# A change to a kernel

A Trainium2 kernel in Tile for eight cores. Each change is traced through the code before it is run; then its result is given, and at the end why.

## The inputs

From the reference program:

~~~python
kernel_name = 'mk_adaln_d1_jaxref_r4_f95c16'
~~~

The reference program's inputs, by name, type and shape, before any split over the cores:

~~~text
L0_attn_u: bfloat16 [1, 2048, 512]
L0_attn_in_proj_w: bfloat16 [2320, 512]
L0_attn_conv_w: bfloat16 [1280, 4]
L0_attn_conv_b: bfloat16 [1280]
L0_attn_dt_bias: bfloat16 [16]
L0_attn_A_log: bfloat16 [16]
L0_attn_D_skip: bfloat16 [16]
L0_attn_norm_w: bfloat16 [1024]
L0_attn_out_proj_w: bfloat16 [512, 1024]
L0_ffn_w_gate: bfloat16 [512, 2048]
L0_ffn_w_up: bfloat16 [512, 2048]
L0_ffn_w_down: bfloat16 [2048, 512]
L0_c: bfloat16 [1, 512]
L0_wmod: bfloat16 [512, 3072]
~~~

## The kernel

This version passes the check below. Lines that stand in the diff are not repeated here, as marked.

~~~python
import numpy as np
import concourse.bass as bass
import concourse.tile as tile
from concourse import mybir
import ml_dtypes
BF = mybir.dt.bfloat16
F32 = mybir.dt.float32
AF = mybir.ActivationFunctionType
OP = mybir.AluOpType
ALL = [list(range(8))]
def input_shard_spec():
    return {"L0_wmod": (None, ("core_a", "core_b", "hbm"))}
def _consts():
    i = np.arange(128)
    ident = np.eye(128)
    neg = np.where(i[None, :] < i[:, None], -1e30, 0.0)
    q, a = i // 16, i % 16
    mk = ((a[:, None] == a[None, :]) & (q[:, None] < q[None, :])).astype(np.float64)
    id3 = np.zeros((128, 16))
    for h in range(16):
        id3[[h, 64 + h, 96 + h], h] = 1.0
    tri = (i[:, None] <= i[None, :]).astype(np.float64)
    cb = np.concatenate([ident, tri, neg, mk, id3], axis=1).astype(ml_dtypes.bfloat16)
    aw = np.zeros((8, 8, 128), np.float32)
    for j in range(8):
        for r in range(8):
            aw[j, r] = ((q < j) & (j < r)).astype(np.float32)
    s3 = np.zeros((24, 8), np.float32)
    for r in range(8):
        s3[3 * r:3 * r + 3, r] = 1.0
    return cb, aw, s3
def kernel(tc, ins, outs):
    nc = tc.nc
    V, S, G, T, SP = nc.vector, nc.scalar, nc.gpsimd, nc.tensor, nc.sync
    u = ins["L0_attn_u"]
    w_in = ins["L0_attn_in_proj_w"]
    w_out = ins["L0_attn_out_proj_w"]
    out = outs[0]
    cbn, awn, s3n = _consts()
    cb_d = nc.inline_tensor(cbn, "const_bf")
    aw_d = nc.inline_tensor(awn, "const_aw")
    s3_d = nc.inline_tensor(s3n, "const_s3")
    nz_d = nc.inline_tensor(np.repeat((np.arange(8) != 0).astype(np.float32), 128).reshape(8, 128, 1), "const_nz")
    import contextlib
    es = contextlib.ExitStack()
    with es:
        cp = es.enter_context(tc.tile_pool(name="cp", bufs=1))
        ep_es = contextlib.ExitStack()
        ep = ep_es.enter_context(tc.tile_pool(name="ep", bufs=1, side="right"))
        pp = es.enter_context(tc.tile_pool(name="pp", bufs=6, space=bass.MemoryType.PSUM))
        pa = es.enter_context(tc.tile_pool(name="pa", bufs=2, space=bass.MemoryType.PSUM))
        def ps(dt=F32, n=512):
            return pp.tile([128, n], dt, tag="b", name="psb")
        def pacc():
            return pa.tile([128, 512], F32, tag="a", name="psa")
        es.enter_context(tc.manual_schedule())
        XTa = cp.tile([128, 8, 2, 128], BF, name="XTa")
        XTb = cp.tile([128, 8, 2, 128], BF, name="XTb")
        ZT = cp.tile([128, 8, 4, 128], BF, name="ZT")
        woT = cp.tile([128, 8, 512], BF, name="woT")
        mall = cp.tile([24, 384], F32, name="mall")
        dall = cp.tile([8, 16], F32, name="dall")
        Sx = cp.tile([128, 1024], BF, name="Sx")
        Pin = cp.tile([128, 1024], BF, name="Pin")
        every = cp.tile([128, 2, 8, 512], BF, name="every")
        cc = es.enter_context(tc.collective(
            replica_groups=ALL, sems=10,
            shared_outs=[t[:] for t in (XTa, XTb, ZT, woT, mall, dall, Sx, Pin, every)]))
        sem_i = [0]
        def bcast(dst, src, **pat):
            sem = cc.sems[sem_i[0]]
            sem_i[0] += 1
            inc = cc.remote_dma_broadcast_einops(dst, src, remote_sem=sem, **pat)
            cc.wait_inc(sem, inc, acquire=[dst])
        ccol = cp.tile([128, 4], BF, name="ccol")
        wm = cp.tile([128, 4, 384], BF, name="wm")
        cb = cp.tile([128, 528], BF, name="cb")
        ident, neg, mk, id3 = cb[:, 0:128], cb[:, 256:384], cb[:, 384:512], cb[:, 512:528]
        cwr = cp.tile([10, 512], BF, name="cwr")
        hv = cp.tile([128, 3, 16], BF, name="hv")
        wn = cp.tile([128, 4, 512], BF, name="wn")
        wnd = cp.tile([16, 512], BF, name="wnd")
        xm = cp.tile([128, 2, 512], BF, name="xm")
        xh = cp.tile([128, 512], BF, name="xh")
        nz = cp.tile([128, 1], F32, name="nz")
        s3 = cp.tile([24, 8], F32, name="s3")
        aw = cp.tile([8, 8, 128], F32, name="aw")
        cbr = cp.tile([1, 1280], BF, name="cbr")
        nw = cp.tile([128, 1], BF, name="nw")
        won = cp.tile([128, 4, 128], BF, name="won")
# ... lines 91 to 105 stand in the diff
        SP.dma_start(wn[:, 0, :], w_in[bass.ds(pid * 128 + 1024, 128), :])
        SP.dma_start(xm[:], u[0, bass.ds(pid * 256, 256), :].rearrange("(t p) d -> p t d", p=128))
        SP.dma_start(xh[0:3, :], u[0, bass.ds((pid * 256 + 2045) % 2048, 3), :])
        SP.dma_start(wn[:, 2:4, :], w_in[2048:2304, :].rearrange("(t p) k -> p t k", p=128))
        SP.dma_start(wnd[:], w_in[2304:2320, :])
        SP.dma_start(nz[:], nz_d[bass.ds(pid, 1), :, :].rearrange("a p o -> (a p) o"))
        SP.dma_start(wn[:, 1, :], w_in[bass.ds(pid * 128, 128), :])
        SP.dma_start(cbr[:], ins["L0_attn_conv_b"][:].unsqueeze(0))
# ... lines 114 to 119 stand in the diff
        V.memset(ones_bf[:], 1.0)
        dA3 = cp.tile([128, 2, 128], F32, name="dA3")
        V.memset(dA3[:], 0.0)
# ... lines 123 to 140 stand in the diff
        mrow = cp.tile([3, 384], F32, name="mrow")
        def w_transpose(src, m, dst, eng):
            p = ps(BF, 1024)
            for k in range(4):
                T.transpose(p[:, k * 128:k * 128 + m], src[:, k * 128:(k + 1) * 128], ident[0:m, 0:m])
            v = p[:, 0:512].rearrange("p (k m) -> p k m", k=4)[:, :, 0:m]
            if eng == 0:
                V.tensor_copy(dst, v)
            else:
                S.copy(dst, v)
        xTm = cp.tile([128, 4, 128], BF, name="xTm")
        zTm = cp.tile([128, 4, 128], BF, name="zTm")
        wTl = cp.tile([128, 4, 272], BF, name="wTl")
        S.copy(mrow[:], pm_[0:3, 0:384])
        bcast(mall[:], mrow[:], repeat="R p f -> S (R p) f")
# ... lines 156 to 174 stand in the diff
        xs = [xm[:, 0, :], xm[:, 1, :], xh[:]]
        mv = cp.tile([128, 3, 2], F32, name="l1mv")
        rs1 = cp.tile([128, 3], F32, name="l1rs")
        st = cp.tile([128, 3, 6], F32, name="l1st")
        xns = [cp.tile([128, 512], BF, name="xn%d" % i) for i in range(3)]
        for i in range(2):
            V.bn_stats(st[:, i, :], xs[i])
            V.bn_aggr(mv[:, i, :], st[:, i, :])
        rsqrt(rs1[:, 0:2], mv[:, 0:2, 1])
        V.bn_stats(st[:, 2, :], xs[2])
        V.bn_aggr(mv[:, 2, :], st[:, 2, :])
# ... lines 186 to 192 stand in the diff
        w_transpose(wn[:, 1, :], 128, zTm[:], 1)
# ... lines 194 to 199 stand in the diff
        mods = cp.tile([128, 24], F32, name="mods")
        modh = cp.tile([128, 8], F32, name="modh")
        ph = []
        for i in range(3):
            p = ps(BF, 1024)
            ph.append(p)
            for k in range(4):
                if i < 2:
                    T.transpose(p[:, k * 128:(k + 1) * 128], xns[i][:, k * 128:(k + 1) * 128], ident)
                else:
                    T.transpose(p[:, k * 4:k * 4 + 4], xns[i][0:4, k * 128:(k + 1) * 128], ident[0:4, 0:4])
        p = ps()
        p3 = p[:, 0:24].rearrange("p (r i) -> p r i", i=3)
        for i in range(3):
            T.matmul(p3[:, :, i], mall[:, i * 128:(i + 1) * 128], s3[:], start=True, stop=True)
        V.tensor_copy(mods[:], p[:, 0:24])
        sa, ca, ga = mods[:, 0:4], mods[:, 4:8], mods[:, 8:12]
        sb_, cb_, gb = mods[:, 12:16], mods[:, 16:20], mods[:, 20:24]
        V.tensor_scalar(ca, ca, 1.0, None, OP.add)
        for k in range(4):
            V.tensor_scalar(hT[:, k, 4:132], ph[0][:, k * 128:(k + 1) * 128], ca[:, k:k + 1], sa[:, k:k + 1], OP.mult, OP.add)
            S.activation(hT[:, k, 132:260], ph[1][:, k * 128:(k + 1) * 128], AF.Identity, bias=sa[:, k:k + 1], scale=ca[:, k:k + 1])
        V.tensor_scalar(modh[:], mods[:, 0:8], nz[:, 0:1], None, OP.mult)
        for k in range(4):
            V.tensor_scalar(hT[:, k, 1:4], ph[2][:, k * 4:k * 4 + 3], modh[:, 4 + k:5 + k], modh[:, k:k + 1], OP.mult, OP.add)
        pd = ps()
        for tt in range(2):
            for k in range(4):
                T.matmul(pd[:, tt * 16:tt * 16 + 16], hT[:, k, 4 + tt * 128:4 + (tt + 1) * 128],
                         wTl[:, k, 256:272], start=(k == 0), stop=(k == 3))
        dtr = cp.tile([128, 2, 16], F32, name="dtr")
        dt = cp.tile([128, 2, 16], F32, name="dt")
        tmp = cp.tile([128, 2, 16], F32, name="tmpdt")
        V.tensor_tensor(dtr[:], pd[:, 0:32].rearrange("p (t h) -> p t h", t=2),
                        hv[:, 0, :].unsqueeze(1).to_broadcast([128, 2, 16]), OP.add)
        V.scalar_tensor_tensor(tmp[:], dtr[:], -1.0, dtr[:], OP.mult, OP.min)
        S.activation(tmp[:], tmp[:], AF.Exp)
        S.activation(tmp[:], tmp[:], AF.Ln, bias=1.0)
        xbc = ep.tile([128, 10, 260], BF, name="xbc")
        def proj_xbc(t, eng):
            p = ps()
            for k in range(4):
                if t >= 8:
                    w = wTl[:, k, (t - 8) * 128:(t - 7) * 128]
                else:
                    w = (XTa, XTb)[k // 2][:, t, k % 2, :]
                T.matmul(p[:, 0:259], w, hT[:, k, 1:260], start=(k == 0), stop=(k == 3))
            if eng == 0:
                V.tensor_copy(xbc[:, t, 1:260], p[:, 0:259])
            else:
# ... lines 250 to 255 stand in the diff
        V.scalar_tensor_tensor(dA[:, 0:2], dt[:], -1.0, negA[:].unsqueeze(1).to_broadcast([128, 2, 16]), OP.mult, OP.mult)
# ... lines 257 to 262 stand in the diff
        pcs = ps()
        T.matmul(pcs[:, 0:256], dA3[:, 0, :], TRI, start=True, stop=True)
        T.matmul(pcs[:, 128:256], dA3[:, 1, :], TRI1, start=False, stop=True, skip_group_check=True)
        dtot = cp.tile([1, 16], F32, name="dtot")
        V.tensor_copy(dtot[:], pde[0:1, 32:48])
        bcast(dall[:], dtot[:], repeat="R p f -> S (R p) f")
        G.memset(wu[0:1, 0, 0:1], 0.0)
        SP.dma_start(wu[:], ins["L0_ffn_w_up"][:, :].rearrange("(k p) i -> p k i", p=128))
        cst = cp.tile([128, 3, 16], F32, name="cst")
        V.tensor_copy(cst[:], pde[:, 0:48].rearrange("p (t h) -> p t h", t=3))
        dec = cp.tile([128, 2, 16], F32, name="dec")
        V.tensor_tensor(dec[:], cst[:, 2:3].to_broadcast([128, 2, 16]), cst[:, 0:2], OP.subtract)
        lnd = cp.tile([128, 2, 16], F32, name="lnd")
        V.tensor_scalar(lnd[:], dt[:], 1e-30, None, OP.max)
        S.activation(dec[:], dec[:], AF.Exp)
        S.activation(lnd[:], lnd[:], AF.Ln)
        wdec = cp.tile([128, 2, 16], BF, name="wdec")
        V.tensor_tensor(wdec[:], dt[:], dec[:], OP.mult)
        V.tensor_tensor(lnd[:], lnd[:], cst[:, 0:2], OP.subtract)
        cs3 = cp.tile([128, 256], BF, name="cs3")
# ... lines 283 to 288 stand in the diff
            for k in range(4):
                T.matmul(p[:, 0:256], diag[:, t * 4 + k, :], xbc[:, t, 1 + k:257 + k], start=(k == 0), stop=(k == 3))
            S.activation(dst, p[:, 0:256], AF.Silu, bias=cbf[:, t - 8:t - 7])
        def conv_tm(ts, tt, dst):
            n = len(ts) * 128
            p = ps()
            T.matmul(p[:, 0:n], ones_bf[0:1, :], cbr[:, ts[0] * 128:ts[0] * 128 + n], start=True, stop=True)
            for i, t in enumerate(ts):
                for k in range(4):
                    o = 1 + k + tt * 128
                    T.matmul(p[:, i * 128:(i + 1) * 128], xbc[:, t, o:o + 128], diag[:, t * 4 + k, :],
                             start=False, stop=True, skip_group_check=True)
            S.activation(dst, p[:, 0:n], AF.Silu)
        BT = cp.tile([128, 256], BF, name="BT")
        CT = cp.tile([128, 256], BF, name="CT")
        Bt = cp.tile([128, 2, 128], BF, name="Bt")
        X = ep.tile([128, 2, 1024], BF, name="X")
        Xw = ep.tile([128, 2, 1024], BF, name="Xw")
# ... lines 307 to 325 stand in the diff
        V.tensor_copy(cbf[:], p[:, 0:2])
        def conv_x(half):
            for tt in range(2):
                xs_ = X[:, tt, half * 512:(half + 1) * 512]
                conv_tm(list(range(half * 4, half * 4 + 4)), tt, xs_)
                hs_ = slice(half * 8, half * 8 + 8)
                x3 = xs_.rearrange("p (h c) -> p h c", c=64)
                sl = slice(half * 512, (half + 1) * 512)
                V.tensor_tensor(Xw[:, tt, sl].rearrange("p (h c) -> p h c", c=64), x3, bc(wdec[:, tt, hs_], h=8), OP.mult)
                G.tensor_tensor(XD[:, tt, sl].rearrange("p (h c) -> p h c", c=64), x3, bc(hv[:, 2, hs_], h=8), OP.mult)
        def clip_gate(x, shape, nm):
            m = cp.tile(shape, F32, name=nm)
            V.scalar_tensor_tensor(m[:], x, -1.0, x, OP.mult, OP.max)
            V.tensor_scalar(m[:], m[:], 0.25, None, OP.max)
            s = cp.tile(shape, F32, name=nm + "s")
# ... lines 341 to 362 stand in the diff
                T.matmul(p[:, 0:256], ZT[:, t, k, :], hT[:, k, 4:260], start=(k == 0), stop=(k == 3))
            S.activation(sz[:, t, :], p[:, 0:256], AF.Silu)
        def state(half):
            p = ps()
            for tt in range(2):
                T.matmul(p[:], Bt[:, tt, :], Xw[:, tt, half * 512:(half + 1) * 512], start=(tt == 0), stop=(tt == 1))
            V.tensor_copy(Ssb[:, half * 512:(half + 1) * 512], p[:])
        state(0)
        conv_cm(8, BT[:])
        conv_cm(9, CT[:])
# ... lines 373 to 405 stand in the diff
        Wp = ep.tile([128, 16, 8, 16], BF, name="Wp")
        for e, E in ((0, V), (1, G)):
# ... lines 408 to 464 stand in the diff
            for j in range(8):
                h = half * 8 + j
# ... lines 467 to 497 stand in the diff
        rms = cp.tile([128, 2], F32, name="rms")
        x2 = cp.tile([128, 2, 512], F32, name="x2")
        hT2 = cp.tile([128, 4, 256], BF, name="hT2")
        mv2 = cp.tile([128, 2, 2], F32, name="l2mv")
        rs2 = cp.tile([128, 2], F32, name="l2rs")
        st2 = cp.tile([128, 2, 6], F32, name="l2st")
        po = [None, None]
        def y_tile(tt):
            tk = slice(tt * 128, (tt + 1) * 128)
            for b in range(2):
                p = ps()
                p3 = p[:].rearrange("p (c l) -> p c l", c=4)
                for c in range(4):
                    t = 4 * b + c
                    T.matmul(p3[:, c, :], Pin[:, t * 128:(t + 1) * 128], CT[:, tk], start=True, stop=True)
                yb = y[:, 4 * b:4 * b + 4, tk]
                V.tensor_tensor(yb, p3, Gz[:, 4 * b:4 * b + 4, tk], OP.mult)
                V.tensor_tensor(yb, yb, Ay[:, 4 * b:4 * b + 4, tk], OP.add)
                S.activation(y2[:, 4 * b:4 * b + 4, tk], yb, AF.Square)
        def o_tile(tt):
            tk = slice(tt * 128, (tt + 1) * 128)
            po[tt] = ps()
            for t in range(8):
                T.matmul(po[tt][:], y[:, t, tk], woT[:, t, :], start=(t == 0), stop=(t == 7))
            pm = ps()
            for t in range(8):
                T.matmul(pm[:, 0:1], y2[:, t, tk], ones_bf[:, 0:1], start=(t == 0), stop=(t == 7))
            rsqrt(rms[:, tt:tt + 1], pm[:, 0:1], scale=1.0 / 1024)
        def x2_tile(tt):
            V.scalar_tensor_tensor(x2[:, tt, :], po[tt][:], rms[:, tt:tt + 1], xm[:, tt, :], OP.mult, OP.add)
            V.bn_stats(st2[:, tt, :], x2[:, tt, :])
            V.bn_aggr(mv2[:, tt, :], st2[:, tt, :])
            rsqrt(rs2[:, tt:tt + 1], mv2[:, tt, 1:2])
            V.tensor_scalar(xns[tt][:], x2[:, tt, :], mv2[:, tt, 0:1], rs2[:, tt:tt + 1], OP.subtract, OP.mult)
        def h2_tile(tt):
            p = ps(BF, 1024)
            for k in range(4):
                T.transpose(p[:, k * 128:(k + 1) * 128], xns[tt][:, k * 128:(k + 1) * 128], ident)
            for k in range(4):
                d = hT2[:, k, tt * 128:(tt + 1) * 128]
                if k < 2:
                    V.tensor_scalar(d, p[:, k * 128:(k + 1) * 128], cb_[:, k:k + 1], sb_[:, k:k + 1], OP.mult, OP.add)
                else:
                    S.activation(d, p[:, k * 128:(k + 1) * 128], AF.Identity, bias=sb_[:, k:k + 1], scale=cb_[:, k:k + 1])
        y_tile(0)
        y_tile(1)
# ... lines 544 to 581 stand in the diff
            V.tensor_tensor(w[:, :, 0:4:3], w[:, :, 0:4:3], c3[:].unsqueeze(2).to_broadcast([128, n, 2, 128]), OP.add)
            V.tensor_tensor(w[:, :, 1:3], w[:, :, 1:3], c1[:, :, 0:3:2], OP.subtract)
            hv_ = hs[:, tt].rearrange("p (g j) l -> p g j l", j=4)
            for j, (op, thr) in enumerate([(OP.is_ge, 2.0), (OP.is_ge, 1.0), (OP.is_le, 0.0), (OP.is_le, 1.0)]):
                V.scalar_tensor_tensor(hv_[:, gs[0]:gs[0] + n, j], w[:, :, j], thr, h[:, :, j], op, OP.mult)
        def down(tt, gs, acc):
            for g in gs:
                for j in range(4):
                    i = g * 4 + j
                    T.matmul(acc[:], hs[:, tt, i, :], wd[:, i, :], start=(i == 0), stop=(i == 15))
        def finish(tt, acc):
            V.tensor_tensor(fo[:, tt, :], acc[:], gbr[:], OP.mult)
# ... lines 594 to 607 stand in the diff
        down(1, [3], acc[1])
        finish(1, acc[1])
~~~

## The check

Each version is built for the chip and then run in the instruction-level simulator with its race detector on. The run must end, and the outputs must be finite and agree with the reference within bounds. A version can fail by a data race, a semaphore race, a deadlock, NaN or inf, wrong values, a read of memory that it has not written, or a refusal by the build. The simulator fills memory that was never written with NaN and refuses most reads of bytes that still belong to an earlier tile. Tile gives a tile its slot at its first write; tiles of one tag take their slots in the order in which the code first writes them, while other ready work may be reordered; a deadlock over slots is found when the kernel is built.

## Change 1, to the kernel above

~~~diff
--- before.py
+++ after.py
@@ -91,15 +91,15 @@
         wg = cp.tile([128, 4, 2048], BF, name="wg")
         wu = cp.tile([128, 4, 2048], BF, name="wu")
         wd = cp.tile([128, 16, 512], BF, name="wd")
+        SP.dma_start(cb[:, 0:128], cb_d[:, 0:128])
+        S.dma_start(cwr[:], ins["L0_attn_conv_w"][:, :].rearrange("(t p) k -> t (p k)", p=128))
         S.dma_start(ccol[:], ins["L0_c"][0, :].rearrange("(k p) -> p k", p=128))
         S.dma_start(wm[:], ins["L0_wmod"][:, :].rearrange("(k p) n -> p k n", p=128))
-        S.dma_start(cwr[:], ins["L0_attn_conv_w"][:, :].rearrange("(t p) k -> t (p k)", p=128))
         S.preload_act_table_set("natural_log_exp_and_others")
-        G.dma_start(cb[:, 0:128], cb_d[:, 0:128])
         G.dma_start(s3[:], s3_d[:, :])
-        G.dma_start(cb[:, 128:528], cb_d[:, 128:528])
         G.dma_start(hv[:, 0, :], ins["L0_attn_dt_bias"][:].partition_broadcast(128))
         G.dma_start(hv[:, 1, :], ins["L0_attn_A_log"][:].partition_broadcast(128))
+        G.dma_start(cb[:, 128:528], cb_d[:, 128:528])
         G.dma_start(hv[:, 2, :], ins["L0_attn_D_skip"][:].partition_broadcast(128))
         pid = SP.partition_id()
         V.memset(xh[:], 0.0)
@@ -114,6 +114,8 @@
         SP.dma_start(won[:], w_out[:, bass.ds(pid * 128, 128)].rearrange("(t p) k -> p t k", p=128))
         SP.dma_start(nw[:], ins["L0_attn_norm_w"][bass.ds(pid * 128, 128)].unsqueeze(1))
         SP.dma_start(aw[:], aw_d[:, :, :])
+        wup = cp.tile([128, 512], BF, name="wup")
+        V.memset(wup[:], 0.0)
         epsc = cp.tile([128, 1], F32, name="epsc")
         V.memset(epsc[:], 1e-5)
         ones_bf = cp.tile([128, 128], BF, name="ones_bf")
@@ -123,18 +125,46 @@
         cf = ep.tile([128, 256], F32, name="cf")
         V.memset(cf[:, 128:256], 1.0)
         TRI, TRI1, ONES = cf[:, 0:256], cf[:, 0:128], cf[:, 128:256]
+        pw = pacc()
+        def warm(n):
+            for _ in range(n):
+                T.matmul(pw[:], wup[:, 0:128], wup[:], start=True, stop=True)
+        diag = ep.tile([128, 40, 128], BF, name="diag")
+        cwf = cp.tile([128, 10, 4], F32, name="cwf")
+        warm(5)
+        pcw = ps(BF, 1024)
+        for k in range(4):
+            T.transpose(pcw[:, k * 10:k * 10 + 10], cwr[:, k:512:4], ident[0:10, 0:10])
+        V.tensor_copy(cwf[:].rearrange("p t k -> p k t"), pcw[:, 0:40].rearrange("p (k t) -> p k t", k=4))
+        def mk_diag(i0, i1, eng=0):
+            for i in range(i0, i1):
+                w = cwf[:, i // 4, i % 4:i % 4 + 1]
+                if eng == 0:
+                    V.tensor_scalar(diag[:, i, :], ident, w, None, OP.mult)
+                else:
+                    S.activation(diag[:, i, :], ident, AF.Copy, scale=w)
         ce = cp.tile([128, 4], F32, name="ce")
         S.activation(ce[:], ccol[:], AF.Exp, scale=-1.0)
+        mk_diag(0, 9, 1)
         V.tensor_scalar(ce[:], ce[:], 1.0, None, OP.add)
+        mk_diag(32, 33)
         V.reciprocal(ce[:], ce[:])
+        mk_diag(33, 34)
         scf = cp.tile([128, 4], F32, name="scf")
         sc = cp.tile([128, 4, 3], BF, name="sc")
         V.tensor_tensor(scf[:], ccol[:], ce[:], OP.mult)
+        mk_diag(34, 35)
         V.tensor_copy(sc[:, :, 0], scf[:])
+        mk_diag(35, 36)
         V.tensor_tensor(scf[:], scf[:], sc[:, :, 0], OP.subtract)
+        mk_diag(36, 37)
         V.tensor_copy(sc[:, :, 1], scf[:])
+        mk_diag(37, 38)
         V.tensor_tensor(scf[:], scf[:], sc[:, :, 1], OP.subtract)
+        mk_diag(38, 39)
         V.tensor_copy(sc[:, :, 2], scf[:])
+        mk_diag(39, 40)
+        warm(3)
         pm_ = ps()
         for k in range(4):
             T.matmul(pm_[0:3, 0:384], sc[:, k, :], wm[:, k, :], start=(k == 0), stop=(k == 3))
@@ -156,19 +186,6 @@
         w_transpose(wn[:, 0, :], 128, xTm[:], 1)
         bcast(XTa[:], xTm[:, 0:2, :], repeat="R p k c -> S p R k c")
         bcast(XTb[:], xTm[:, 2:4, :], repeat="R p k c -> S p R k c")
-        diag = ep.tile([128, 40, 128], BF, name="diag")
-        cwf = cp.tile([128, 10, 4], F32, name="cwf")
-        pcw = ps(BF, 1024)
-        for k in range(4):
-            T.transpose(pcw[:, k * 10:k * 10 + 10], cwr[:, k:512:4], ident[0:10, 0:10])
-        V.tensor_copy(cwf[:].rearrange("p t k -> p k t"), pcw[:, 0:40].rearrange("p (k t) -> p k t", k=4))
-        def mk_diag(t0, t1, eng=0):
-            for t in range(t0, t1):
-                for k in range(4):
-                    if eng == 0:
-                        V.tensor_scalar(diag[:, t * 4 + k, :], ident, cwf[:, t, k:k + 1], None, OP.mult)
-                    else:
-                        S.activation(diag[:, t * 4 + k, :], ident, AF.Copy, scale=cwf[:, t, k:k + 1])
         def rsqrt(dst, src, scale=1.0):
             S.activation(dst, src, AF.Ln, bias=epsc[:, 0:1], scale=scale)
             S.activation(dst, dst, AF.Exp, scale=-0.5)
@@ -186,7 +203,6 @@
         rsqrt(rs1[:, 2:3], mv[:, 2:3, 1])
         for i in range(3):
             V.tensor_scalar(xns[i][:], xs[i], mv[:, i, 0:1], rs1[:, i:i + 1], OP.subtract, OP.mult)
-        mk_diag(8, 9, 1)
         w_transpose(wn[:, 2, :], 128, wTl[:, :, 0:128], 1)
         w_transpose(wn[:, 3, :], 128, wTl[:, :, 128:256], 0)
         w_transpose(wnd[:], 16, wTl[:, :, 256:272], 0)
@@ -194,6 +210,8 @@
         bcast(ZT[:], zTm[:], repeat="R p k c -> S p R k c")
         G.memset(wg[0:1, 0, 0:1], 0.0)
         SP.dma_start(wg[:], ins["L0_ffn_w_gate"][:, :].rearrange("(k p) i -> p k i", p=128))
+        mk_diag(9, 13, 1)
+        mk_diag(13, 16)
         negA = cp.tile([128, 16], F32, name="negA")
         S.activation(negA[:], hv[:, 1, :], AF.Exp)
         hT = ep.tile([128, 4, 260], BF, name="hT")
@@ -250,6 +268,7 @@
                 S.copy(xbc[:, t, 1:260], p[:, 0:259])
         proj_xbc(8, 1)
         proj_xbc(9, 1)
+        proj_xbc(0, 1)
         V.tensor_copy(TRI1, cb[:, 128:256])
         V.scalar_tensor_tensor(dt[:], dtr[:], 0.0, tmp[:], OP.max, OP.add)
         dA = cp.tile([128, 3, 16], F32, name="dA")
@@ -257,6 +276,7 @@
         V.tensor_tensor(dA[:, 2], dA[:, 0], dA[:, 1], OP.add)
         for o in (0, 64, 96):
             V.tensor_copy(dA3[:, :, o:o + 16], dA[:, 0:2])
+        proj_xbc(1, 0)
         pde = ps()
         T.matmul(pde[:, 0:32], TRI1, dA[:, 0:2].rearrange("p t h -> p (t h)"), start=True, stop=True)
         T.matmul(pde[:, 16:48].rearrange("p (t h) -> p t h", t=2), ONES, dA[:, 0:3:2], start=False, stop=True, skip_group_check=True)
@@ -283,6 +303,10 @@
         r1 = cp.tile([128, 256], F32, name="r1")
         ecs = cp.tile([16, 256], BF, name="ecs")
         S.activation(ecs[:], pcs[0:16, 0:256], AF.Exp)
+        V.tensor_copy(cs3[:], pcs[:, 0:256])
+        V.tensor_tensor(r1[:], pcs[:, 0:256], cs3[:], OP.subtract)
+        V.tensor_copy(cs3[64:128, :], r1[64:128, :])
+        V.tensor_tensor(cs3[96:128, :], r1[96:128, :], cs3[96:128, :], OP.subtract)
         cbf = cp.tile([128, 2], F32, name="cbf")
         def conv_cm(t, dst):
             p = ps()
@@ -307,19 +331,74 @@
         XD = ep.tile([128, 2, 1024], BF, name="XD")
         def bc(a, n=64, h=16):
             return a.unsqueeze(2).to_broadcast([128, h, n])
-        mk_diag(0, 2)
-        proj_xbc(0, 0)
-        proj_xbc(1, 0)
-        mk_diag(2, 4)
+        M0 = ep.tile([128, 16, 256], BF, name="M0")
+        M1 = ep.tile([128, 16, 128], BF, name="M1")
+        CBs = cp.tile([128, 384], BF, name="CBs")
+        sz = ep.tile([128, 8, 256], BF, name="sz")
+        sel2 = cp.tile([16, 8, 128], BF, name="sel2")
+        def sel(h):
+            return id3[:, h:h + 1].to_broadcast([128, 128])
+        def seg0(i):
+            p = ps()
+            p3 = p[:].rearrange("p (h l) -> p h l", h=2)
+            for j in range(2):
+                T.matmul(p3[:, j, :], sel(2 * i + j), cs3[:], start=(j == 0), stop=True, skip_group_check=True)
+            T.matmul(p3[:, :, 0:128], ident, neg.unsqueeze(1).to_broadcast([128, 2, 128]), start=False, stop=True, skip_group_check=True)
+            for j in range(2):
+                h = 2 * i + j
+                S.activation(M0[:, h, :], p3[:, j, :], AF.Exp, bias=lnd[:, 0, h:h + 1])
+            V.tensor_tensor(M0[:, 2 * i:2 * i + 2, :], M0[:, 2 * i:2 * i + 2, :],
+                            CBs[:, 0:256].unsqueeze(1).to_broadcast([128, 2, 256]), OP.mult)
+        def seg1(i):
+            p = ps()
+            p3 = p[:].rearrange("p (h l) -> p h l", h=4)
+            for j in range(4):
+                T.matmul(p3[:, j, :], sel(4 * i + j), cs3[:, 128:256], start=(j == 0), stop=True, skip_group_check=True)
+            T.matmul(p3, ident, neg.unsqueeze(1).to_broadcast([128, 4, 128]), start=False, stop=True, skip_group_check=True)
+            for j in range(4):
+                h = 4 * i + j
+                S.activation(M1[:, h, :], p3[:, j, :], AF.Exp, bias=lnd[:, 1, h:h + 1])
+        Ay = cp.tile([128, 8, 256], BF, name="Ay")
+        Gz = cp.tile([128, 8, 256], BF, name="Gz")
+        def ydiag(b):
+            p = ps()
+            p3 = p[:].rearrange("p (c l) -> p c l", c=2)
+            for c in range(2):
+                t = 2 * b + c
+                for tt in range(2):
+                    T.matmul(p3[:, c, tt * 128:(tt + 1) * 128], XD[:, tt, t * 128:(t + 1) * 128], ident,
+                             start=(c == 0 and tt == 0), stop=True, skip_group_check=True)
+            for c in range(2):
+                for e in range(2):
+                    h = 4 * b + 2 * c + e
+                    T.matmul(p3[e * 64:e * 64 + 64, c, :], X[:, 0, h * 64:h * 64 + 64], M0[:, h, :],
+                             start=False, stop=True, skip_group_check=True)
+                    T.matmul(p3[e * 64:e * 64 + 64, c, 128:256], X[:, 1, h * 64:h * 64 + 64], M1[:, h, :],
+                             start=False, stop=True, skip_group_check=True)
+            V.tensor_tensor(Ay[:, 2 * b:2 * b + 2, :], p3, sz[:, 2 * b:2 * b + 2, :], OP.mult)
+        def gz(b):
+            p = ps()
+            p3 = p[:].rearrange("p (c l) -> p c l", c=2)
+            for c in range(2):
+                t = 2 * b + c
+                T.matmul(p3[:, c, :], sel2[:, t, :], ecs[:], start=True, stop=True)
+            V.tensor_tensor(Gz[:, 2 * b:2 * b + 2, :], p3, sz[:, 2 * b:2 * b + 2, :], OP.mult)
         proj_xbc(2, 0)
-        mk_diag(4, 6, 1)
         proj_xbc(3, 0)
-        mk_diag(6, 8)
-        mk_diag(9, 10, 1)
+        mk_diag(16, 22)
+        proj_xbc(4, 0)
+        seg1(0)
+        mk_diag(22, 27)
+        proj_xbc(5, 0)
+        seg1(1)
+        mk_diag(27, 32)
+        proj_xbc(6, 0)
+        seg1(2)
+        proj_xbc(7, 0)
+        seg1(3)
+        S.preload_act_table_set("silu_and_others")
         for tt in range(2):
             conv_tm([8], tt, Bt[:, tt, :])
-        proj_xbc(4, 0)
-        proj_xbc(5, 0)
         p = ps()
         for i in range(2):
             T.matmul(p[:, i:i + 1], cbr[0:1, 1024 + i * 128:1152 + i * 128], ones_bf[0:1, 0:1], start=True, stop=True)
@@ -341,22 +420,24 @@
             V.tensor_scalar(s[:], x, 0.0, 2.0, OP.is_ge, OP.mult)
             V.scalar_tensor_tensor(m[:], s[:], -1.0, m[:], OP.add, OP.mult)
             return m
-        conv_x(0)
-        proj_xbc(6, 0)
-        proj_xbc(7, 0)
         gac = clip_gate(ga, [128, 4], "gac")
         for t in range(4):
             V.tensor_scalar(won[:, t, :], won[:, t, :], gac[:, t:t + 1], None, OP.mult)
         nwf = cp.tile([128, 1], F32, name="nwf")
         V.tensor_copy(nwf[:], nw[:])
+        conv_x(0)
         wom = cp.tile([128, 512], BF, name="wom")
         p = ps(BF, 1024)
         for t in range(4):
             T.transpose(p[:, t * 128:(t + 1) * 128], won[:, t, :], ident)
         V.tensor_scalar(wom[:], p[:, 0:512], nwf[:, 0:1], None, OP.mult)
+        V.tensor_scalar(cb_, cb_, 1.0, None, OP.add)
+        gbc = clip_gate(gb, [128, 4], "gbc")
+        gbB = cp.tile([128, 4, 128], BF, name="gbB")
+        V.tensor_copy(gbB[:], gbc[:].unsqueeze(2).to_broadcast([128, 4, 128]))
+        V.tensor_copy(sel2[:].rearrange("p t (a b) -> p (t a) b", a=2), ident[0:16, 0:16].unsqueeze(2).to_broadcast([16, 16, 64]))
         conv_x(1)
         Ssb = cp.tile([128, 1024], BF, name="Ssb")
-        sz = ep.tile([128, 8, 256], BF, name="sz")
         def zproj(t):
             p = ps()
             for k in range(4):
@@ -373,33 +454,25 @@
         state(1)
         bcast(Sx[:], Ssb[:], rearrange="R (S a) f -> S (R a) f")
         bcast(woT[:], wom[:], repeat="R p f -> S p R f")
-        CBs = cp.tile([128, 384], BF, name="CBs")
-        for t in range(4):
+        for t in range(2):
             zproj(t)
-        V.tensor_copy(cs3[:], pcs[:, 0:256])
-        V.tensor_tensor(r1[:], pcs[:, 0:256], cs3[:], OP.subtract)
-        V.tensor_copy(cs3[64:128, :], r1[64:128, :])
-        V.tensor_tensor(cs3[96:128, :], r1[96:128, :], cs3[96:128, :], OP.subtract)
         p = ps()
         T.matmul(p[:, 0:256], BT[:, 0:128], CT[:], start=True, stop=True)
         T.matmul(p[:, 256:384], BT[:, 128:256], CT[:, 128:256], start=True, stop=True)
         V.tensor_copy(CBs[:], p[:, 0:384])
+        V.tensor_tensor(M1[:], M1[:], CBs[:, 256:384].unsqueeze(1).to_broadcast([128, 16, 128]), OP.mult)
+        for t in range(2, 5):
+            zproj(t)
         pl = ps()
         for r in range(8):
             T.matmul(pl[:, r * 16:r * 16 + 16], aw[:, r, :], dall[:], start=True, stop=True)
-        sel2 = cp.tile([16, 8, 128], BF, name="sel2")
-        V.tensor_copy(sel2[:].rearrange("p t (a b) -> p (t a) b", a=2), ident[0:16, 0:16].unsqueeze(2).to_broadcast([16, 16, 64]))
-        for t in range(4, 8):
-            zproj(t)
-        V.tensor_scalar(cb_, cb_, 1.0, None, OP.add)
-        gbc = clip_gate(gb, [128, 4], "gbc")
-        gbB = cp.tile([128, 4, 128], BF, name="gbB")
-        V.tensor_copy(gbB[:], gbc[:].unsqueeze(2).to_broadcast([128, 4, 128]))
         p = ps()
         for k in range(4):
             T.matmul(p[:, k * 128:(k + 1) * 128], gbB[:, k, :], ident, start=True, stop=True)
         gbr = cp.tile([128, 512], F32, name="gbr")
         V.tensor_copy(gbr[:], p[:])
+        for t in range(5, 8):
+            zproj(t)
         S.preload_act_table_set("natural_log_exp_and_others")
         coef = cp.tile([128, 8, 16], BF, name="coef")
         S.activation(coef[:], pl[:, 0:128].rearrange("p (r h) -> p r h", r=8), AF.Exp)
@@ -408,57 +481,6 @@
             hh = slice(e * 8, e * 8 + 8)
             E.tensor_tensor(Wp[:, hh], coef[:].rearrange("p r h -> p h r")[:, hh].unsqueeze(3).to_broadcast([128, 8, 8, 16]),
                             mk.rearrange("p (r a) -> p r a", r=8).unsqueeze(1).to_broadcast([128, 8, 8, 16]), OP.mult)
-        M0 = ep.tile([128, 16, 256], BF, name="M0")
-        M1 = ep.tile([128, 16, 128], BF, name="M1")
-        def sel(h):
-            return id3[:, h:h + 1].to_broadcast([128, 128])
-        def seg0(i):
-            p = ps()
-            p3 = p[:].rearrange("p (h l) -> p h l", h=2)
-            for j in range(2):
-                T.matmul(p3[:, j, :], sel(2 * i + j), cs3[:], start=(j == 0), stop=True, skip_group_check=True)
-            T.matmul(p3[:, :, 0:128], ident, neg.unsqueeze(1).to_broadcast([128, 2, 128]), start=False, stop=True, skip_group_check=True)
-            for j in range(2):
-                h = 2 * i + j
-                S.activation(M0[:, h, :], p3[:, j, :], AF.Exp, bias=lnd[:, 0, h:h + 1])
-            V.tensor_tensor(M0[:, 2 * i:2 * i + 2, :], M0[:, 2 * i:2 * i + 2, :],
-                            CBs[:, 0:256].unsqueeze(1).to_broadcast([128, 2, 256]), OP.mult)
-        def seg1(i):
-            p = ps()
-            p3 = p[:].rearrange("p (h l) -> p h l", h=4)
-            for j in range(4):
-                T.matmul(p3[:, j, :], sel(4 * i + j), cs3[:, 128:256], start=(j == 0), stop=True, skip_group_check=True)
-            T.matmul(p3, ident, neg.unsqueeze(1).to_broadcast([128, 4, 128]), start=False, stop=True, skip_group_check=True)
-            for j in range(4):
-                h = 4 * i + j
-                S.activation(M1[:, h, :], p3[:, j, :], AF.Exp, bias=lnd[:, 1, h:h + 1])
-            V.tensor_tensor(M1[:, 4 * i:4 * i + 4, :], M1[:, 4 * i:4 * i + 4, :],
-                            CBs[:, 256:384].unsqueeze(1).to_broadcast([128, 4, 128]), OP.mult)
-        Ay = cp.tile([128, 8, 256], BF, name="Ay")
-        Gz = cp.tile([128, 8, 256], BF, name="Gz")
-        def ydiag(b):
-            p = ps()
-            p3 = p[:].rearrange("p (c l) -> p c l", c=2)
-            for c in range(2):
-                t = 2 * b + c
-                for tt in range(2):
-                    T.matmul(p3[:, c, tt * 128:(tt + 1) * 128], XD[:, tt, t * 128:(t + 1) * 128], ident,
-                             start=(c == 0 and tt == 0), stop=True, skip_group_check=True)
-            for c in range(2):
-                for e in range(2):
-                    h = 4 * b + 2 * c + e
-                    T.matmul(p3[e * 64:e * 64 + 64, c, :], X[:, 0, h * 64:h * 64 + 64], M0[:, h, :],
-                             start=False, stop=True, skip_group_check=True)
-                    T.matmul(p3[e * 64:e * 64 + 64, c, 128:256], X[:, 1, h * 64:h * 64 + 64], M1[:, h, :],
-                             start=False, stop=True, skip_group_check=True)
-            V.tensor_tensor(Ay[:, 2 * b:2 * b + 2, :], p3, sz[:, 2 * b:2 * b + 2, :], OP.mult)
-        def gz(b):
-            p = ps()
-            p3 = p[:].rearrange("p (c l) -> p c l", c=2)
-            for c in range(2):
-                t = 2 * b + c
-                T.matmul(p3[:, c, :], sel2[:, t, :], ecs[:], start=True, stop=True)
-            V.tensor_tensor(Gz[:, 2 * b:2 * b + 2, :], p3, sz[:, 2 * b:2 * b + 2, :], OP.mult)
         Pb = Ssb
         def prefix(half):
             p = ps()
@@ -467,31 +489,27 @@
                 T.matmul(p[:, j * 64:(j + 1) * 64], Wp[:, h, :, :].rearrange("p r a -> p (r a)"),
                          Sx[:, h * 64:(h + 1) * 64], start=True, stop=True, skip_group_check=True)
             V.tensor_copy(Pb[:, half * 512:(half + 1) * 512], p[:])
+        seg0(0)
+        seg0(1)
         gz(0)
         gz(1)
-        seg0(0)
-        seg0(1)
+        seg0(2)
         prefix(0)
-        gz(2)
-        seg1(0)
+        seg0(3)
         prefix(1)
         bcast(Pin[:], Pb[:], rearrange="R (S a) f -> S (R a) f")
         G.memset(wd[0:1, 0, 0:1], 0.0)
         SP.dma_start(wd[:].rearrange("p (g j) d -> p g j d", j=4),
                      ins["L0_ffn_w_down"][:, :].rearrange("(g p j) d -> p g j d", p=128, j=4))
+        ydiag(0)
+        seg0(4)
+        gz(2)
+        seg0(5)
+        ydiag(1)
+        seg0(6)
         gz(3)
-        seg0(2)
-        ydiag(0)
-        seg0(3)
-        seg1(1)
-        seg0(4)
-        ydiag(1)
-        seg0(5)
-        seg1(2)
-        seg0(6)
+        seg0(7)
         ydiag(2)
-        seg0(7)
-        seg1(3)
         ydiag(3)
         y = cp.tile([128, 8, 256], BF, name="y")
         y2 = sz
@@ -544,38 +562,44 @@
         o_tile(0)
         x2_tile(0)
         o_tile(1)
+        warm(4)
         h2_tile(0)
-        x2_tile(1)
-        h2_tile(1)
         ep_es.close()
         wk = es.enter_context(tc.tile_pool(name="wk", bufs=2, side="right", reuse_waits="tile"))
         lp = es.enter_context(tc.tile_pool(name="lp", bufs=1, side="right", reuse_waits="tile"))
         hs = lp.tile([128, 2, 16, 128], BF, name="hs")
         fin = lp.tile([128, 2, 512], BF, name="fin")
         fo = lp.tile([128, 2, 512], F32, name="fo")
-        def gate_up(tt, gs):
+        def gu_mm(tt, g):
+            tk = slice(tt * 128, (tt + 1) * 128)
+            r = []
+            for w in (wg, wu):
+                p = ps()
+                for j in range(4):
+                    c0 = g * 512 + j
+                    for k in range(4):
+                        T.matmul(p[:, j * 128:(j + 1) * 128], w[:, k, c0:c0 + 509:4], hT2[:, k, tk],
+                                 start=(k == 0), stop=(k == 3))
+                r.append(p[:].rearrange("p (j l) -> p j l", j=4))
+            return r
+        def select(tt, gs, pgu):
             n = len(gs)
-            tk = slice(tt * 128, (tt + 1) * 128)
+            E2 = G if n == 2 else V
             h = wk.tile([128, n, 4, 128], BF, name="h%d" % n)
             sg = wk.tile([128, n, 4, 128], BF, name="sg%d" % n)
-            for i, g in enumerate(gs):
-                pg, pu = ps(), ps()
-                for (p, w) in ((pg, wg), (pu, wu)):
-                    for j in range(4):
-                        c0 = g * 512 + j
-                        for k in range(4):
-                            T.matmul(p[:, j * 128:(j + 1) * 128], w[:, k, c0:c0 + 509:4], hT2[:, k, tk],
-                                     start=(k == 0), stop=(k == 3))
-                S.activation(sg[:, i], pg[:].rearrange("p (j l) -> p j l", j=4), AF.Silu)
-                V.tensor_tensor(h[:, i], pu[:].rearrange("p (j l) -> p j l", j=4), sg[:, i], OP.mult)
+            ub = wk.tile([128, n, 4, 128], BF, name="ub%d" % n)
             a = sg
-            S.activation(a[:], h[:], AF.Abs)
+            for i in range(n):
+                S.activation(sg[:, i], pgu[i][0], AF.Silu)
+                S.copy(ub[:, i], pgu[i][1])
+                V.tensor_tensor(h[:, i], ub[:, i], sg[:, i], OP.mult)
+                S.activation(a[:, i], h[:, i], AF.Abs)
             c1 = wk.tile([128, n, 3, 128], BF, name="c1%d" % n)
             c2 = wk.tile([128, n, 2, 128], BF, name="c2%d" % n)
             c3 = wk.tile([128, n, 128], BF, name="c3%d" % n)
             V.tensor_tensor(c1[:], a[:, :, 0:3], a[:, :, 1:4], OP.is_ge)
-            V.tensor_tensor(c2[:], a[:, :, 0:2], a[:, :, 2:4], OP.is_ge)
-            V.tensor_tensor(c3[:], a[:, :, 0], a[:, :, 3], OP.is_ge)
+            E2.tensor_tensor(c2[:], a[:, :, 0:2], a[:, :, 2:4], OP.is_ge)
+            E2.tensor_tensor(c3[:], a[:, :, 0], a[:, :, 3], OP.is_ge)
             w = wk.tile([128, n, 4, 128], BF, name="w%d" % n)
             V.tensor_tensor(w[:, :, 0:2], c1[:, :, 0:2], c2[:], OP.add)
             V.tensor_tensor(w[:, :, 2:4], c1[:, :, 1:3], c2[:], OP.add)
@@ -594,14 +618,19 @@
             V.tensor_tensor(fin[:, tt, :], fo[:, tt, :], x2[:, tt, :], OP.add)
             bcast(every[:, tt], fin[:, tt, :], repeat="R p f -> S p R f")
             SP.dma_start(out[0, :, :].rearrange("(r t p) d -> t p r d", r=8, p=128)[tt], every[:, tt])
+        def gate_up(tt, gs):
+            select(tt, gs, [gu_mm(tt, g) for g in gs])
         acc = [pacc(), pacc()]
-        gate_up(0, [0, 1])
+        p0 = gu_mm(0, 0)
+        x2_tile(1)
+        h2_tile(1)
+        select(0, [0, 1], [p0, gu_mm(0, 1)])
         gate_up(0, [2, 3])
         down(0, [0, 1], acc[0])
         gate_up(1, [0, 1])
         down(0, [2, 3], acc[0])
+        gate_up(1, [2])
         finish(0, acc[0])
-        gate_up(1, [2])
         gate_up(1, [3])
         down(1, [0, 1], acc[1])
         down(1, [2], acc[1])
~~~

### Trace

1. Hunks, in order.
- Loads: `cb[:, 0:128]` moves to SP, `cwr` moves up, `cb[:, 128:528]` comes later.
- New `wup` (cp, [128,512] bf16) and its memset.
- New `pw = pacc()` (tag "a") with `warm`; `diag`, `cwf` and `pcw` move up; `mk_diag` now takes flat indices and is spread around.
- The `cs3`/`r1` chain, which reads `pcs`, moves up next to `ecs`.
- `proj_xbc` calls move earlier; `seg1` moves before the state work, and its multiply by `CBs` becomes one operation on `M1`.
- `cb_`, `gbc`, `gbB`, `sel2`, the `zproj` calls and the `seg0`/`gz`/`ydiag` calls are reordered.
- The tail splits `gate_up` into `gu_mm` and `select`, adds `ub`, puts some compares on GpSimd, and delays `x2_tile(1)`, `h2_tile(1)` and `finish(0)`.

2. Early loads. `pcw` transposes read `cwr` and `ident[0:10, 0:10]`, both loaded by code that stands above. Of `cb`, `mk_diag` reads only `ident`, columns 0:128, loaded by SP. `neg`, `mk`, `id3` and the triangle copy come from columns 128:528, still loaded by GpSimd before any use. Every writer precedes its reader under the same tile, so Tile emits the waits.

3. Is `diag` complete under the flat index? Calls: 0–8 and 9–12 on ScalarE, 13–15, 16–21, 22–26, 27–31 and 32–39 on VectorE. That is 40 entries, each once. For i=0 the scalar is `cwf[:, 0, 0:1]`, for i=22 it is `cwf[:, 5, 2:3]`, for i=39 it is `cwf[:, 9, 3:4]`, matching the reader `diag[:, t * 4 + k, :]`. `conv_tm([8])` needs 32–35, `conv_x(0)` 0–15, `conv_x(1)` 16–31, `conv_cm(9)` 36–39; all are written earlier in the code.

4. Tag "a" has two slots and now three tiles: `pw`, `acc[0]`, `acc[1]`. Could `acc[1]` wait for ever? `pw` is written by `warm(5)`, `warm(3)` and last by `warm(4)` after `o_tile(1)`. `acc[0]` is first written in `down(0, [0, 1], acc[0])` and `acc[1]` in `down(1, [0, 1], acc[1])`, both later on TensorE. The last accessor of `pw` is a TensorE matmul ahead of them, so its slot comes free. No reader of `pw` exists; `wup` is zeroed first, so no NaN enters.

5. Tag "b", six banks. `pcs` is now read to the end before the `seg1` calls, so pressure falls there. The three `ph` overlap the mods tile and then `pd` as before; `proj_xbc(0, 1)` and `proj_xbc(1, 0)` are each drained by a copy that follows at once. At the tail: `gu_mm(0, 0)` holds 2 and `po[1]` holds 1, making 3; `x2_tile(1)` frees `po[1]`, `h2_tile(1)` takes 1, then `gu_mm(0, 1)` takes 2, giving at most 5. `gate_up(0, [2, 3])` takes 4 while the earlier `select` drains 4; the third and fourth wait for ScalarE reads `S.activation(sg[:, i], pgu[i][0], AF.Silu)` and `S.copy(ub[:, i], pgu[i][1])` already issued. Those reads, and what stands ahead of them on ScalarE, need only work written earlier in the code. No cycle.

6. SBUF, in bytes per partition, with tiles padded to 32. Shared tiles: 46656. Loads from `ccol` to `won`: 21248; `wg`, `wu`, `wd`: 49152; running 117056. `wup`, `epsc`, `ones_bf`, `dA3`: 2336. `cwf` through `wTl`: 6016. Layer-norm tiles: 3232. `negA`, mods, dt and cs group, `cbf`: 3424. `BT`, `CT`, `Bt`, `CBs`, `sel2`, `Ay`, `Gz`: 12544. Gates, `nwf`, `wom`, `gbB`, `Ssb`, `gbr`, `coef`: 6560. `y` through `st2`: 10400. cp is 161568.
ep: 1024 + 10240 + 2080 + 5216 + 3×4096 + 8192 + 4096 + 4096 + 4096 = 51328. Sum 212896. The Trainium skill's SBUF page gives about 208 KiB usable, 212992 bytes. It fits with 96 bytes left; a further small reservation by the builder cannot be seen on these lines.

7. Right side after `ep_es.close()`. wk for n=2: 2048×4 + 1536 + 1024 + 512 = 11264; n=1: 5632; two bufs make 33792. lp is 14336. Together 48128, below 51328, so `ub` does not raise the peak. `x2_tile(1)` and `h2_tile(1)` after the close touch `x2`, `xm`, `xns`, `hT2`, all cp; `y2` (that is `sz`, in ep) was last read in `o_tile(1)`.

8. Does `seg1` read anything too early? It needs `cs3`, finished by the moved four VectorE lines; `lnd`, finished by its subtract; `ident`, `id3`, `neg`. The later `V.tensor_tensor(M1[:], M1[:], CBs[:, 256:384]...)` covers 16 heads once, after `CBs` is copied, before `ydiag(0)`. For `M0`, `ydiag(b)` needs heads 4b..4b+3, so seg0(2b) and seg0(2b+1): pairs (0,1), (2,3), (4,5), (6,7) all precede their `ydiag`.

9. Once-only updates. `cb_` gets 1.0 once, before `h2_tile`. `zproj` covers 0–1, 2–4, 5–7; `ydiag` and `gz` come later. `sel2` is written before `gz(0)`.

10. Broadcasts: `mall`, `XTa`, `XTb`, `ZT`, `dall`, `Sx`, `woT`, `Pin`, and two of `every` make 10, equal to `sems=10`, each with its own semaphore. `finish(0)` moves but remains before `finish(1)`.

11. New operands in `select`. ScalarE copies PSUM to `ub`; VectorE multiplies SBUF operands. GpSimd compares read `a` and write `c2`, `c3`, all SBUF, so the no-PSUM rule for GpSimd holds. `a = sg`: `Abs` overwrites `sg[:, i]` after VectorE read it, and Tile tracks that write-after-read. Rounding the up-projection to bf16 adds one rounding before an `h` that is bf16 already; a close ranking could flip rarely, small against a tolerance for bf16.

12. Table sets. `silu_and_others` is preloaded after the last `seg1` Exp; the Trainium skill does not list that name, though it follows the naming of the others. Silu work follows until the exp set is loaded again.

13. Weighing: no certain fault was found. The riskiest new access is the third tag "a" tile, closed by `warm(4)` preceding `down(1, [0, 1], acc[1])`. The thinnest margin is the 96 bytes of step 6, a possible build refusal. The forecast is a pass.

Verdict before the run: it passes the check (chance of passing: 77 in 100).

### Result

The version was refused by the build.

~~~text
AssertionError: tensor_tensor on nc.gpsimd: is_ge with in0 dt.bfloat16, in1 dt.bfloat16 and out dt.bfloat16 has no Pool-engine datapath: with a floating-point out the Pool engine runs only pow, or add, subtract and mult on floating-point inputs (neuron-cc: NCC_IBIR766 "the Pool engine only supports pow/add/subtract/mult for float TensorTensor", or NCC_IXCG966 / NCC_IXCG083 when in0 is a 32- or 64-bit integer); use nc.vector.tensor_tensor
~~~

## Trying a fix

The build refuses a `tensor_tensor` on `nc.gpsimd` whose op is `is_ge` with both inputs and the output bfloat16: with a floating-point output the Pool engine runs only pow, add, subtract and mult. The change brings this in with `E2 = G if n == 2 else V` in `select`. At `select(0, [0, 1], ...)` `n` is 2, so `E2` is `nc.gpsimd`, and `E2.tensor_tensor(c2[:], ...)` is an `OP.is_ge` over slices of `a`, which is the bf16 tile `sg`, into the bf16 tile `c2`. The next line, for `c3`, has the same fault. Step 11 checked only that these operands lie in SBUF. A repair has to run both compares on an engine that has them, as the unchanged code did with VectorE. The other printed GpSimd `tensor_tensor` operations, for `XD` and `Wp`, are multiplications and may stay.

~~~diff
--- before.py
+++ after.py
@@ -585,5 +585,4 @@
         def select(tt, gs, pgu):
             n = len(gs)
-            E2 = G if n == 2 else V
             h = wk.tile([128, n, 4, 128], BF, name="h%d" % n)
             sg = wk.tile([128, n, 4, 128], BF, name="sg%d" % n)
@@ -599,6 +598,6 @@
             c3 = wk.tile([128, n, 128], BF, name="c3%d" % n)
             V.tensor_tensor(c1[:], a[:, :, 0:3], a[:, :, 1:4], OP.is_ge)
-            E2.tensor_tensor(c2[:], a[:, :, 0:2], a[:, :, 2:4], OP.is_ge)
-            E2.tensor_tensor(c3[:], a[:, :, 0], a[:, :, 3], OP.is_ge)
+            V.tensor_tensor(c2[:], a[:, :, 0:2], a[:, :, 2:4], OP.is_ge)
+            V.tensor_tensor(c3[:], a[:, :, 0], a[:, :, 3], OP.is_ge)
             w = wk.tile([128, n, 4, 128], BF, name="w%d" % n)
             V.tensor_tensor(w[:, :, 0:2], c1[:, :, 0:2], c2[:], OP.add)
~~~

Both compares run on VectorE in the form that the kernel used before the change, so the refusal goes. No tile, slot or semaphore is added, and `c2` and `c3` keep their place before the additions that read them. What remains is what the refusal may have hidden: the 96 bytes of SBUF margin counted in step 6, bank order at the tail, and the bf16 rounding of the up-projection. The first weighs most, but a pass is likelier. Chance of passing: 77 in 100.

The patched version was refused by the build.

~~~text
ValueError: Not enough space for pool "ep" with 50.125 kb per partition, max_allocated=0 in MemoryType.SB. There was 50.0625 kb per partition left
Pool allocated at kernel.py:49
~~~

### A second try, on top of the first

The run shows that the first fault is gone and another one, which it hid, now shows. The pool `ep` needs 50.125 kb per partition, which is 51328 bytes, exactly the sum of step 6, but 50.0625 kb, or 51264 bytes, is left: 64 bytes too few. Step 6 left 212992 - 161568 = 51424 bytes for `ep`, so 160 bytes more are taken than it counted, likely by the small reservation that it mentions. What the change adds to `cp` is chiefly `wup`, [128, 512] in bf16, 1024 bytes that hold only zeros. A repair has to free at least 64 bytes. One block of 128 columns, 256 bytes, repeated four times as the moving operand, gives the same warm matmuls over 512 columns and frees 768 bytes. Other tiles there carry data.

~~~diff
--- before.py
+++ after.py
@@ -115,5 +115,5 @@
         SP.dma_start(nw[:], ins["L0_attn_norm_w"][bass.ds(pid * 128, 128)].unsqueeze(1))
         SP.dma_start(aw[:], aw_d[:, :, :])
-        wup = cp.tile([128, 512], BF, name="wup")
+        wup = cp.tile([128, 128], BF, name="wup")
         V.memset(wup[:], 0.0)
         epsc = cp.tile([128, 1], F32, name="epsc")
@@ -129,5 +129,5 @@
         def warm(n):
             for _ in range(n):
-                T.matmul(pw[:], wup[:, 0:128], wup[:], start=True, stop=True)
+                T.matmul(pw[:].rearrange("p (j l) -> p j l", j=4), wup[:], wup[:].unsqueeze(1).to_broadcast([128, 4, 128]), start=True, stop=True)
         diag = ep.tile([128, 40, 128], BF, name="diag")
         cwf = cp.tile([128, 10, 4], F32, name="cwf")
~~~

The room left for `ep` grows by 768 to 52032 bytes against 51328 needed, so 704 stay free. The later `wk` and `lp` take 48128 on the same side, less than `ep`. The broadcast operand has the form that `seg1` already uses with `neg`, and all of `wup` is still zeroed. Left open are bank order at the tail and the bf16 rounding through `ub`. Chance of passing: 82 in 100.

The patched version passed the check.

The pass confirms that both refusals are gone; it does not explain the 160 bytes that step 6 missed, and the patched version was not run on a chip. The patch cures both faults for the check. It gives up the GpSimd compares for n = 2, but keeps the 512-column warm matmuls.

## Why change 1 failed

The operation and its dtypes decide the first fault, by the Pool rule in the first message. Before the change, both compares stood on `V`, and the printed GpSimd `tensor_tensor` calls, for `XD` and for `Wp`, used `OP.mult`, which the rule allows.

The second fault is one of space: a pool has to fit in what the other pools and the builder leave of each partition. Without `wup`, the kernel before the change had 1024 bytes more for `ep`.

On a chip. The build refuses this version, so no program exists and nothing reaches a chip.

The trace in hindsight. Step 11 went wrong. It checked only the memory of the operands of `E2.tensor_tensor(c2[:], a[:, :, 0:2], a[:, :, 2:4], OP.is_ge)`, so that "the no-PSUM rule for GpSimd holds". That the Pool engine has this compare for bfloat16 was assumed. The removed lines had both compares on `V`, a hint to check the operation before the move.

Step 6 also went wrong in its verdict, "It fits with 96 bytes left". Its sum for `ep` is borne out by the second message, and it warned of a small reservation that the lines do not show. The space left was 160 bytes less than it reckoned, so a margin of 96 decided nothing. Step 13 named that margin as a possible build refusal and still forecast a pass.

To carry over. When a change moves an elementwise instruction from VectorE to GpSimd, check the operation together with its input and output dtypes against what the Pool engine supports, besides checking that no operand is in PSUM. When it adds a tile, do not count a margin of a few dozen bytes per partition as a fit, since the builder may take more than the printed tiles.
